# A change to a kernel

A Trainium2 kernel in raw Bass. Each change is traced through the code before it is run; then its result is given, and at the end why.

## The inputs

From the reference program:

~~~python
kernel_name = 'mk_adj_ffn_d1_adj_r2_56a2d4'
~~~

The reference program's inputs, by name, type and shape:

~~~text
x: float32 [8, 1024, 128]
adj: float32 [8, 1024, 1024]
nodemask: float32 [8, 1024]
L0_gnn_weight: float32 [5, 128, 128]
L0_gnn_w_ih: float32 [384, 128]
L0_gnn_w_hh: float32 [384, 128]
L0_gnn_b_ih: float32 [384]
L0_gnn_b_hh: float32 [384]
L0_ffn_Wr: float32 [128, 8]
L0_ffn_br: float32 [8]
L0_ffn_W1: float32 [8, 128, 256]
L0_ffn_b1: float32 [8, 256]
L0_ffn_W2: float32 [8, 256, 128]
L0_ffn_b2: float32 [8, 128]
L0_ffn_gamma: float32 [128]
L0_ffn_beta: float32 [128]
~~~

## The kernel

This version passes the check below. Parts that the changes do not touch are left out, as marked.

~~~python
from contextlib import ExitStack
import concourse.bass as bass
from concourse import mybir
ALU = mybir.AluOpType
ACT = mybir.ActivationFunctionType
F32 = mybir.dt.float32
F32R = mybir.dt.float32r
U8 = mybir.dt.uint8
U32 = mybir.dt.uint32
AX_X = mybir.AxisListType.X
P = 128
LN_EPS = 1e-5
TOP_K = 2
# ... lines 14 to 16 left out
def build_gnn_ffn(nc, x, adj, nodemask, gnn_w, w_ih, w_hh, b_ih, b_hh, Wr, br, W1, b1, W2, b2, gamma, beta, out):
    B, N, D = x.shape
    LAYERS = gnn_w.shape[0]
    E, _, F = W1.shape
    KB = N // P
    HW = N // 2
    HK = KB // 2
    G = 3 * D
    PAIRS = B // 2
# ... lines 26 to 29 left out
    FB = F // P
    UNITS = 2 * TOP_K * FB
    CAPACITY = float(-(-B * N * 5 // (4 * E)))
    assert D == P and HW == 512 and CHUNKS == SLOTS * (LAYERS - 1) and FB == 2 and UNITS == 8 and PAIRS >= 2
    wc_dram = nc.dram_tensor("wc_dram", [LAYERS, P, 2 * G], F32, kind="Internal").ap()
    x1_dram = nc.dram_tensor("x1_dram", [B, N, D], F32, kind="Internal").ap()
    z_dram = nc.dram_tensor("z_dram", [B, N, D], F32, kind="Internal").ap()
    def batch(t, b):
        return t.rearrange("b (k p) d -> b p k d", p=P)[b]
    adj_rows = adj.rearrange("b i j -> (b i) j")
    with ExitStack() as whole:
        def alloc_in(stack, space):
            return lambda name, shape, dt=F32: stack.enter_context(space(name, shape, dt))
        def sem_in(stack):
            return lambda name: stack.enter_context(nc.semaphore(name))
        sb = alloc_in(whole, nc.sbuf_tensor)
        sem = sem_in(whole)
# ... lines 47 to 52 stand in the diff
            eng.sem_inc(waits_passed, 1)
        def token_stats(dve, blocks, src, stat6, mv, step_sem, step, done_sem):
            if not (isinstance(step, int) and step == 1):
                dve.wait_ge(done_sem, step - 1)
            for k in range(blocks):
                ins = nc.vector.bn_stats(stat6[:, k, :], src[:, k, :])
            ins.then_inc(step_sem, 1)
            dve.wait_ge(step_sem, step)
            detach(dve)
            for k in range(blocks):
                ins = nc.vector.bn_aggr(mv[:, k, :], stat6[:, k, :])
            ins.then_inc(done_sem, 1)
        def inverse_deviation(pool, mv, rstd, stats_sem, stats_count, step_sem, step, done_sem):
            pool.wait_ge(stats_sem, stats_count)
            detach(pool)
            blocks = mv.shape[1]
            nc.gpsimd.tensor_scalar(rstd[:, 0:blocks], mv[:, :, 1], LN_EPS, None, ALU.add).then_inc(step_sem, 1)
            pool.wait_ge(step_sem, step)
            nc.gpsimd.tensor_tensor(rstd[:, 0:blocks], rstd[:, 0:blocks], neg_half[:, 0:blocks], ALU.pow).then_inc(done_sem, 1)
# ... lines 72 to 83 left out
        with ExitStack() as phase1:
            sb = alloc_in(phase1, nc.sbuf_tensor)
            sem = sem_in(phase1)
# ... lines 87 to 91 left out
            hT = [sb(f"hT{n}", [P, N]) for n in range(2)]
            hT_hi = [sb(f"hT_hi{n}", [P, N], F32R) for n in range(2)]
            hT_lo = [sb(f"hT_lo{n}", [P, N], F32R) for n in range(2)]
            nat_hi = [sb(f"nat_hi{n}", [P, KB, D], F32R) for n in range(2)]
# ... lines 96 to 103 stand in the diff
            gate_z = [sb(f"gate_z{h}", [P, HW]) for h in range(2)]
# ... lines 105 to 111 stand in the diff
            rstd_first = sb("rstd_first", [P, KB])
            a_first = [exact(a_next[:, 4 * r:4 * r + 4, :]).rearrange("p c n -> p (c n)") for r in range(4)] + [a_raw[:, r] for r in range(2)]
# ... lines 114 to 118 left out
            stats_step, stats_done, norm_step = sem("stats_step"), sem("stats_done"), sem("norm_step")
            ln1_done = [sem(f"ln1_done{n}") for n in range(2)]
            xbuf_loaded = [sem(f"xbuf_loaded{n}") for n in range(2)]
            def compare_first(c):
                nc.vector.tensor_scalar(a_mat[c // KB][:, c % KB, :], a_first[c % 6], 0.0, None, ALU.not_equal).then_inc(a_compared, 1)
            with ExitStack() as stage0:
# ... lines 125 to 139 left out
                def _(sp):
                    sp.dma_start(w_ih_nat[:], w_ih.rearrange("(g p) d -> p g d", p=P)).then_inc(w_loaded, 16)
                    sp.dma_start(w_hh_nat[:], w_hh.rearrange("(g p) d -> p g d", p=P)).then_inc(w_loaded, 16)
                    sp.dma_start(w_nat[:], gnn_w.rearrange("l d e -> d l e")).then_inc(w_loaded, 16)
                    for lane in range(2):
                        sp.dma_start(xn[lane][:], batch(x, lane)).then_inc(x_loaded[lane], 16)
                    for c in range(CHUNKS - 2):
                        if c >= 6:
                            sp.wait_ge(a_compared, c - 5)
                        sp.dma_start(a_first[c % 6], adj_rows[c * P:(c + 1) * P, :]).then_inc(first_loaded[c % 6], 16)
                @block.scalar
                def _(act):
                    act.dma_start(mask_nat[:], nodemask.rearrange("b (k p) -> (b k) p", p=P)).then_inc(mask_loaded, 16)
                    with nc.allow_non_contiguous_dma(reason="384 bias values, one per partition"):
                        act.dma_start(bias_ih[:], b_ih.rearrange("(g p) -> p g", p=P)).then_inc(bias_loaded, 16)
                        act.dma_start(bias_hh[:], b_hh.rearrange("(g p) -> p g", p=P)).then_inc(bias_loaded, 16)
                    act.wait_ge(transposed, 2)
                    nc.scalar.activation(w_hhT[:, 0:G], ps_hh[:], ACT.Copy).then_inc(hi_done, 1)
                    for n in range(LAYERS):
                        act.wait_ge(wc_done, n + 1)
                        nc.scalar.activation(wc_split[n][:, 0:G], ps_wc[n % 2][:], ACT.Copy).then_inc(hi_done, 1)
                        act.wait_ge(wc_lo_done, n + 1)
                        if n == 0:
                            nc.scalar.activation(w_cur[1][:], w_cur[0][:], ACT.Copy).then_inc(w_cur_loaded[1], 16)
                            act.sem_inc(w_cur_loaded[0], 16)
                        act.dma_start(wc_dram[n], exact(wc_split[n])).then_inc(wc_stored, 16)
                @block.gpsimd
# ... lines 167 to 176 stand in the diff
                @block.tensor
                def _(pe):
# ... lines 179 to 230 left out
            with ExitStack() as stage1:
                ps1, sem = alloc_in(stage1, nc.psum_tensor), sem_in(stage1)
                ps_agg = [ps1(f"ps_agg{h}", [P, HW]) for h in range(2)]
# ... lines 234 to 244 left out
                hT_hi_done = [sem(f"hT_hi_done{n}") for n in range(2)]
# ... lines 246 to 251 stand in the diff
                def hblocks(h):
                    return slice(h * HK, (h + 1) * HK)
# ... lines 254 to 258 left out
                def _(sp):
# ... lines 260 to 292 left out
                            weights(1, 0, S_PAIR * (p + 1))
# ... lines 294 to 306 stand in the diff
                        pool.dma_start(batch(x1_dram, b), xbuf[lane][:]).then_inc(x1z_stored, 16)
                        norm_apply(pool, KB, xbuf[lane], z_nat, mv2[lane], rstd, stats_done, number + 1,
# ... lines 309 to 311 left out
                        pool.dma_start(batch(z_dram, b), z_nat[:]).then_inc(x1z_stored, 16)
                        nc.gpsimd.tensor_tensor(z_fold[:], z_nat[:, 0:HK, :], z_nat[:, HK:KB, :], ALU.add).then_inc(fold_step, 1)
                        pool.wait_ge(fold_step, 3 * b + 1)
                        nc.gpsimd.tensor_tensor(z_fold[:, 0:2, :], z_fold[:, 0:2, :], z_fold[:, 2:4, :], ALU.add).then_inc(fold_step, 1)
                        pool.wait_ge(fold_step, 3 * b + 2)
# ... lines 317 to 324 stand in the diff
                    with pool.Fori(0, PAIRS - 1) as p:
                        for lane in range(2):
                            number = 4 * p + 2 + lane
                            norm_apply(pool, KB, xn[lane], xn[lane], mv1[lane], rstd, stats_done, number + 1,
# ... lines 329 to 337 stand in the diff
                        for k in range(HK):
                            tr = nc.tensor.transpose(ps_t[h][:, k * P:(k + 1) * P], xn[lane][:, h * HK + k, :], ident[:])
# ... lines 340 to 386 left out
                    def slot(p, l, q, edge="", last=False):
# ... lines 388 to 391 left out
                        def turn_result():
# ... lines 393 to 401 left out
                            if edge == "tail" and q == 3:
                                if last:
                                    pe.wait_ge(x1_done, 4 * p + 1)
# ... lines 405 to 411 stand in the diff
                            pe.wait_ge(ln1_done[1], p + 1)
# ... lines 413 to 419 left out
                        if edge == "tail" and q >= 2 and not last:
                            pe.wait_ge(x1_done, 4 * p - 1 + q)
# ... lines 422 to 444 left out
                    with pe.Fori(0, PAIRS - 1) as p:
                        pair(p, False)
# ... lines 447 to 454 stand in the diff
                        nc.scalar.activation(nat_hi[lane][:, hblocks(h), :], xn[lane][:, hblocks(h), :],
# ... lines 456 to 526 left out
                def _(dve):
# ... lines 528 to 530 left out
                    def new_x_features(lane, h, n):
                        dve.wait_ge(hT_hi_done[lane], 2 * n + 2)
                        nc.vector.tensor_tensor(hT_lo[lane][:, half(h)], ps_t[h][:], exact(hT_hi[lane][:, half(h)]),
                                                ALU.subtract).then_inc(hT_ready[lane], 1)
                    def final_state(p, lane, h):
                        if h == 0:
                            dve.wait_ge(xbuf_loaded[lane], 16 * p + 16)
                            detach(dve)
                        for k in range(HK):
                            x_block = xbuf[lane][:, h * HK + k, :]
                            ins = nc.vector.scalar_tensor_tensor(x_block, ps_t[h][:, k * P:(k + 1) * P],
# ... lines 542 to 547 stand in the diff
                        lane, h = q // 2, q % 2
                        before_lane, before_h = before(q)
                        at_start = isinstance(p, int) and p == 0 and edge == "head"
                        if not (edge == "tail" and q == 3 and last):
# ... lines 552 to 557 stand in the diff
                        dve.wait_ge(in_mm, s + 1)
                        dve.wait_ge(cand_done, s + 1)
                        nc.vector.tensor_tensor(cand[h][:], ps_in[:], cand[h][:], ALU.add).then_inc(pre_done, 1)
# ... lines 561 to 579 left out
                        if edge == "tail" and not last:
                            dve.wait_ge(agg_done, 4 * t + 2 * lane + 2)
                            nc.vector.tensor_copy(a_mat[lane][:, 4 * h + 2:4 * h + 4, :],
                                                  a_next[:, KB * lane + 4 * h + 2:KB * lane + 4 * h + 4, :]).then_inc(a_dve[lane], 1)
# ... lines 584 to 593 stand in the diff
                            dve.wait_ge(x1_done, 4 * p)
                            token_stats(dve, KB, xbuf[1], stat6, mv2[1], stats_step, 4 * p + 2, stats_done)
                        dve.wait_ge(n_act, s + 1)
                        nc.vector.tensor_tensor(diff[:], hT[lane][:, half(h)], cand[h][:], ALU.subtract).then_inc(diff_done, 1)
                        dve.wait_ge(z_act, s + 1)
                        dve.wait_ge(diff_done, s + 1)
                        nc.vector.tensor_tensor(gate_z[h][:], gate_z[h][:], diff[:], ALU.mult).then_inc(zd_done, 1)
                        dve.wait_ge(zd_done, s + 1)
                        nc.vector.tensor_tensor(hT[lane][:, half(h)], cand[h][:], gate_z[h][:], ALU.add).then_inc(h_done, 1)
# ... lines 603 to 624 left out
                    for c in range(KB, CHUNKS):
# ... lines 626 to 629 left out
                        if c == KB + 3:
                            dve.wait_ge(agg_hi_done, 1)
                            nc.vector.tensor_tensor(agg_lo[0][:], ps_agg[0][:], exact(agg_hi[0][:]), ALU.subtract).then_inc(agg_split, 1)
# ... lines 633 to 637 left out
                    with dve.Fori(0, PAIRS - 1) as p:
                        pair(p, False)
# ... lines 640 to 649 stand in the diff
            w_raw = [sb(f"w_raw{i}", [P, TOP_K, 2 * F]) for i in range(2)]
            w_hi = [sb(f"w_hi{i}", [P, TOP_K, 2 * F], F32R) for i in range(2)]
            w_lo = [sb(f"w_lo{i}", [P, TOP_K, 2 * F], F32R) for i in range(2)]
            z_in = [sb(f"z_in{i}", [P, KB, D]) for i in range(2)]
            z_res = [sb(f"z_res{i}", [P, KB, D]) for i in range(2)]
            x_res = [sb(f"x_res{i}", [P, KB, D]) for i in range(2)]
# ... lines 656 to 664 left out
            b1_sel = sb("b1_sel", [P, FB, C])
            b2_mix = sb("b2_mix", [P, B])
            top_w_all = sb("top_w_all", [P, C])
            gamma_all, beta_all = sb("gamma_all", [P, D]), sb("beta_all", [P, D])
            expert_row = sb("expert_row", [1, C], U32)
# ... lines 670 to 803 stand in the diff
            w_raw_loaded = [sem(f"w_raw_loaded{i}") for i in range(2)]
# ... lines 805 to 808 left out
            y_mm, y_copied, yt_done, res_added, res_step, res_stats = (
# ... lines 810 to 815 stand in the diff
            def following(bt):
# ... lines 817 to 825 left out
            def hblocks(h):
                return slice(h * HK, (h + 1) * HK)
# ... lines 828 to 841 left out
            def _(sp):
# ... lines 843 to 849 left out
                def refill(bt):
# ... lines 851 to 856 left out
                    sp.dma_start(z_in[parity][:], batch(z_dram, number(bt) + 2)).then_inc(z_in_loaded[parity], 16)
                def store(bt, h):
                    sp.wait_ge(out_step, 4 * (2 * number(bt) + h) + 4)
                    sp.dma_start(batch(out, number(bt))[:, hblocks(h), :], res[h][:]).then_inc(out_stored[h], 16)
                def residuals(bt):
# ... lines 862 to 873 stand in the diff
                        refill((i + 1, parity))
# ... lines 875 to 885 left out
            def _(pool):
                def split_first_weights(bt):
                    parity = bt[1]
                    for k in range(TOP_K):
                        pool.wait_ge(w_hi_done, 2 * number(bt) + k + 1)
                        nc.gpsimd.tensor_tensor(w_lo[parity][:, k, 0:F], w_raw[parity][:, k, 0:F], exact(w_hi[parity][:, k, 0:F]),
                                                ALU.subtract).then_inc(w1_split, 1)
                def finish(bt, h):
# ... lines 894 to 897 left out
                    inverse_deviation(pool, mvb[h], rstdb[h], res_stats, n + 1, out_step, 4 * n + 1, rstd_done)
                    pool.wait_ge(x_res_loaded[parity], 16 * i + 16)
                    nc.gpsimd.tensor_tensor(x_half, x_half, beta_all[:].unsqueeze(1).to_broadcast(shape), ALU.add).then_inc(out_step, 1)
                    pool.wait_ge(out_normed, n + 1)
# ... lines 902 to 907 stand in the diff
                    for parity in range(2):
# ... lines 909 to 915 left out
            def _(pe):
# ... lines 917 to 943 left out
                def second_product(bt, u):
# ... lines 945 to 951 left out
                    mm = nc.tensor.matmul(ps_y[h][:], w_l, g_hi[u % 4][:], start=False, stop=(u % 4 == 3))
                    if u % 4 == 3:
                        mm.then_inc(y_mm, 1)
                def step(bt, u, last):
                    if not (last and u + 3 >= UNITS):
                        first_product(*ahead(bt, u, 3))
                    second_product(bt, u)
                    if u == 1 and not is_first(bt):
                        features_to_tokens(previous(bt), 1)
                    if u == 2 and not last:
                        tokens_to_features(following(bt), 0)
                    if u == 5:
# ... lines 964 to 970 stand in the diff
                first_product((0, 0), 2)
# ... lines 972 to 974 left out
            def _(act):
                def round_tokens(bt, h):
                    act.wait_ge(zt_done, 2 * number(bt) + h + 1)
                    nc.scalar.activation(zT_hi[:, half(h)], ps_zt[:], ACT.Copy).then_inc(zt_hi_done, 1)
                def copy_mixture(bt, h):
                    act.wait_ge(y_mm, 2 * number(bt) + h + 1)
                    detach(act)
                    nc.scalar.activation(yT[h][:], ps_y[h][:], ACT.Identity,
                                         bias=b2_mix[:, bass.ds(number(bt), 1)]).then_inc(y_copied, 1)
# ... lines 984 to 1002 left out
                def step(bt, u, last):
                    if not (last and u + 2 >= UNITS):
                        activate(*ahead(bt, u, 2))
                    if u == 0 and not is_first(bt):
                        copy_mixture(previous(bt), 1)
                    if u in (1, 2) and not last:
                        round_weights(following(bt), u - 1)
                    if u == 3 and not last:
                        round_tokens(following(bt), 0)
                    if u == 4:
# ... lines 1013 to 1021 stand in the diff
                steps(act, step)
                copy_mixture(LAST_BATCH, 1)
            @block.vector
            def _(dve):
                def split_tokens(bt, h):
                    dve.wait_ge(zt_hi_done, 2 * number(bt) + h + 1)
                    nc.vector.tensor_tensor(zT_lo[:, half(h)], ps_zt[:], exact(zT_hi[:, half(h)]), ALU.subtract).then_inc(zt_split, 1)
# ... lines 1029 to 1056 left out
                def step(bt, u, last):
# ... lines 1058 to 1067 left out
                    if u == 3 and not last:
                        split_tokens(following(bt), 0)
                    if u == 6:
# ... lines 1071 to 1079 stand in the diff
                steps(dve, step)
                apply_norm(LAST_BATCH, 0)
# ... lines 1082 to 1099 left out
~~~

## The check

Each version is built for the chip and then run in the instruction-level simulator with its race detector on. The run must end, and the outputs must be finite and agree with the reference within bounds. A version can fail by a data race, a semaphore race, a deadlock, NaN or inf, wrong values, a read of memory that it has not written, or a refusal by the build. The simulator fills memory that was never written with NaN and refuses most reads of bytes that still belong to an earlier tile.

## Change 1, to the kernel above

~~~diff
--- before.py
+++ after.py
@@ -47,6 +47,18 @@
         ident = sb("ident", [P, P])
         zsum = sb("zsum", [P, B, D])
         neg_half = sb("neg_half", [P, KB])
+        ones, minus_ones = sb("ones", [P, P]), sb("minus_ones", [P, P])
+        iota_e = sb("iota_e", [B, E])
+        xbuf = [sb(f"xbuf{n}", [P, KB, D]) for n in range(2)]
+        xn = [sb(f"xn{n}", [P, KB, D]) for n in range(2)]
+        mv2 = [sb(f"mv2_{n}", [P, KB, 2]) for n in range(2)]
+        rstd_last = [sb(f"rstd_last{n}", [P, KB]) for n in range(2)]
+        mean_rstd = [sb(f"mean_rstd{n}", [P, KB]) for n in range(2)]
+        sumT = sb("sumT", [P, B])
+        Wr_sb, br_row = sb("Wr_sb", [P, E]), sb("br_row", [1, E])
+        b1_sb, b2_sb = sb("b1_sb", [E, F]), sb("b2_sb", [E, D])
+        gb_row = sb("gb_row", [1, 2, D])
+        params_loaded, wr_scaled = sem("params_loaded"), sem("wr_scaled")
         ident_zero, ident_ready, consts_ready = sem("ident_zero"), sem("ident_ready"), sem("consts_ready")
         waits_passed = sem("waits_passed")
         def detach(eng):
@@ -96,8 +108,6 @@
             nat_lo = [sb(f"nat_lo{n}", [P, KB, D], F32R) for n in range(2)]
             agg_hi = [sb(f"agg_hi{h}", [P, HW], F32R) for h in range(2)]
             agg_lo = [sb(f"agg_lo{h}", [P, HW], F32R) for h in range(2)]
-            xbuf = [sb(f"xbuf{n}", [P, KB, D]) for n in range(2)]
-            xn = [sb(f"xn{n}", [P, KB, D]) for n in range(2)]
             z_nat = sb("z_nat", [P, KB, D])
             z_fold = sb("z_fold", [P, HK, D])
             cand = [sb(f"cand{h}", [P, HW]) for h in range(2)]
@@ -105,7 +115,6 @@
             diff = sb("diff", [P, HW])
             stat6 = sb("stat6", [P, KB, 6])
             mv1 = [sb(f"mv1_{n}", [P, KB, 2]) for n in range(2)]
-            mv2 = [sb(f"mv2_{n}", [P, KB, 2]) for n in range(2)]
             rstd = sb("rstd", [P, KB])
             bias_ih, bias_hh, bias_rz = sb("bias_ih", [P, 3]), sb("bias_hh", [P, 3]), sb("bias_rz", [P, 2])
             mask_tok = sb("mask_tok", [P, B * KB])
@@ -167,10 +176,14 @@
                 def _(pool):
                     nc.gpsimd.memset(ident[:], 0.0).then_inc(ident_zero, 1)
                     nc.gpsimd.memset(neg_half[:], -0.5).then_inc(consts_ready, 1)
+                    nc.gpsimd.memset(ones[:], 1.0).then_inc(consts_ready, 1)
+                    nc.gpsimd.memset(minus_ones[:], -1.0).then_inc(consts_ready, 1)
+                    nc.gpsimd.iota(iota_e[:], pattern=[[1, E]], base=0, channel_multiplier=0,
+                                   allow_small_or_imprecise_dtypes=True).then_inc(consts_ready, 1)
                     pool.wait_ge(ident_zero, 1)
                     nc.gpsimd.affine_select(out=ident[:], in_=ident[:], compare_op=ALU.not_equal, fill=1.0, base=0,
                                             pattern=[[-1, P]], channel_multiplier=1).then_inc(ident_ready, 1)
-                    pool.wait_ge(consts_ready, 1)
+                    pool.wait_ge(consts_ready, 4)
                     inverse_deviation(pool, mv1[0], rstd_first, stats_done, 1, norm_step, 1, norm_step)
                     norm_apply(pool, KB, xn[1], xn[1], mv1[1], rstd, stats_done, 2, norm_step, 3, ln1_done[1])
                     pool.wait_ge(ln1_done[1], 1)
@@ -246,6 +259,8 @@
                 hT_ready = [sem(f"hT_ready{n}") for n in range(2)]
                 x1_done, ln2_done, fold_step = sem("x1_done"), sem("ln2_done"), sem("fold_step")
                 x1z_stored = sem("x1z_stored")
+                last_stat_step, last_stats, last_step = sem("last_stat_step"), sem("last_stats"), sem("last_step")
+                sums_done, sums_copied, x_last_stored = sem("sums_done"), sem("sums_copied"), sem("x_last_stored")
                 block = stage1.enter_context(nc.Block())
                 def half(h):
                     return slice(h * HW, (h + 1) * HW)
@@ -294,13 +309,21 @@
                     for c in range(CHUNKS - 2, CHUNKS):
                         sp.wait_ge(a_compared, c - 5)
                         sp.dma_start(a_first[c % 6], adj_rows[c * P:(c + 1) * P, :]).then_inc(first_loaded[c % 6], 16)
+                    for dst, src in ((Wr_sb[:], Wr), (br_row[:], br.rearrange("(o e) -> o e", o=1)), (b1_sb[:], b1), (b2_sb[:], b2),
+                                     (gb_row[:, 0, :], gamma.rearrange("(o d) -> o d", o=1)),
+                                     (gb_row[:, 1, :], beta.rearrange("(o d) -> o d", o=1))):
+                        sp.dma_start(dst, src).then_inc(params_loaded, 16)
                     sp.wait_ge(wc_stored, 16 * LAYERS)
                     with sp.Fori(0, PAIRS - 1) as p:
                         pair(p, False)
                     pair(PAIRS - 1, True)
+                    for lane in range(2):
+                        sp.wait_ge(x1_done, 4 * (PAIRS - 1) + 2 * lane + 2)
+                        sp.dma_start(batch(x1_dram, B - 2 + lane), xbuf[lane][:]).then_inc(x_last_stored, 16)
+                    sp.wait_ge(x_last_stored, 32)
                 @block.gpsimd
                 def _(pool):
-                    def norm_out(p, lane, number, last):
+                    def norm_out(p, lane, number):
                         b = 2 * p + lane
                         pool.wait_ge(x1_done, 2 * b + 2)
                         detach(pool)
@@ -317,8 +340,7 @@
                         nc.gpsimd.tensor_tensor(zsum[:, b, :], z_fold[:, 0, :], z_fold[:, 1, :], ALU.add).then_inc(fold_step, 1)
                         pool.wait_ge(x1z_stored, 32 * b + 32)
                         pool.wait_ge(fold_step, 3 * b + 3)
-                        if not last:
-                            pool.dma_start(xbuf[lane][:], batch(x, b + 2)).then_inc(xbuf_loaded[lane], 16)
+                        pool.dma_start(xbuf[lane][:], batch(x, b + 2)).then_inc(xbuf_loaded[lane], 16)
                     pool.wait_ge(first_loaded[(CHUNKS - 1) % 6], 16 * ((CHUNKS - 1) // 6 + 1))
                     for lane in range(2):
                         pool.dma_start(xbuf[lane][:], batch(x, lane)).then_inc(xbuf_loaded[lane], 16)
@@ -329,9 +351,16 @@
                                        norm_step, 2 * number + 1, ln1_done[lane])
                             pool.wait_ge(ln1_done[lane], p + 2)
                         for lane in range(2):
-                            norm_out(p, lane, 4 * p + 4 + lane, False)
-                    for lane in range(2):
-                        norm_out(PAIRS - 1, lane, 4 * PAIRS - 2 + lane, True)
+                            norm_out(p, lane, 4 * p + 4 + lane)
+                    pool.wait_ge(params_loaded, 96)
+                    nc.gpsimd.tensor_scalar(Wr_sb[:], Wr_sb[:], 1.0 / N, None, ALU.mult).then_inc(wr_scaled, 1)
+                    for n in range(4):
+                        lane, h = n // 2, n % 2
+                        inverse_deviation(pool, mv2[lane][:, hblocks(h), :], rstd_last[lane][:, hblocks(h)], last_stats, n + 1,
+                                          last_step, 3 * n + 1, last_step)
+                        pool.wait_ge(last_step, 3 * n + 2)
+                        nc.gpsimd.tensor_tensor(mean_rstd[lane][:, hblocks(h)], mv2[lane][:, hblocks(h), 0],
+                                                rstd_last[lane][:, hblocks(h)], ALU.mult).then_inc(last_step, 1)
                 @block.tensor
                 def _(pe):
                     def x_to_features(lane, h):
@@ -405,7 +434,11 @@
                                 else:
                                     pe.wait_ge(hT_ready[0], 2 * t + 3)
                             state_to_tokens(s, q)
-                        gates(s, t, q, very_first, turn_result)
+                        if last and edge == "tail" and q == 3:
+                            gates(s, t, q, False, lambda: None)
+                            turn_result()
+                        else:
+                            gates(s, t, q, very_first, turn_result)
                         if edge == "head" and q < 2:
                             if not (isinstance(p, int) and p == 0):
                                 pe.wait_ge(x1_done, 4 * p - 1 + q)
@@ -447,8 +480,25 @@
                         slot(p + 1, 0, 0, "head")
                         slot(p + 1, 0, 1, "head")
                     pair(PAIRS - 1, True)
+                    ps_sums = ps_agg[0]
+                    pe.wait_ge(fold_step, 3 * (B - 2))
+                    pe.wait_ge(consts_ready, 4)
+                    for b in range(B - 2):
+                        mm = nc.tensor.matmul(ps_sums[:, b:b + 1], zsum[:, b, :], ones[:, 0:1], start=True, stop=True)
+                    mm.then_inc(sums_done, 1)
                     pe.wait_ge(x1_done, 4 * PAIRS - 2)
                     state_to_tokens(S_PAIR * PAIRS, 0)
+                    for lane in range(2):
+                        col = B * (lane + 1)
+                        for k in range(KB):
+                            if k % HK == 0:
+                                pe.wait_ge(last_step, 3 * (2 * lane + k // HK) + 3)
+                            nc.tensor.matmul(ps_sums[:, col:col + 1], xbuf[lane][:, k, :], rstd_last[lane][:, k:k + 1],
+                                             start=(k == 0), stop=(k == KB - 1))
+                        for h in range(2):
+                            mm = nc.tensor.matmul(ps_sums[:, col + 1:col + 1 + HK], minus_ones[:], mean_rstd[lane][:, hblocks(h)],
+                                                  start=(h == 0), stop=(h == 1))
+                        mm.then_inc(sums_done, 1)
                 @block.scalar
                 def _(act):
                     def new_x_tokens(lane, h):
@@ -542,6 +592,11 @@
                                                                  mask_tok[:, bass.ds((2 * p + lane) * KB + h * HK + k, 1)],
                                                                  x_block, ALU.mult, ALU.add)
                         ins.then_inc(x1_done, 1)
+                    def half_stats(n):
+                        lane, h = n // 2, n % 2
+                        dve.wait_ge(x1_done, 4 * (PAIRS - 1) + n + 1)
+                        token_stats(dve, HK, xbuf[lane][:, hblocks(h), :], stat6, mv2[lane][:, hblocks(h), :],
+                                    last_stat_step, n + 1, last_stats)
                     def slot(p, l, q, edge="", last=False):
                         t = LAYERS * p + l
                         s = SLOTS * t + q
@@ -552,6 +607,9 @@
                             dve.wait_ge(agg_hi_done, s + 2)
                             nc.vector.tensor_tensor(agg_lo[1 - h][:], ps_agg[1 - h][:], exact(agg_hi[1 - h][:]),
                                                     ALU.subtract).then_inc(agg_split, 1)
+                        if edge == "tail" and q == 2 and last:
+                            dve.wait_ge(stats_done, 4 * PAIRS - 2)
+                            half_stats(0)
                         dve.wait_ge(r_act, s + 1)
                         dve.wait_ge(hn_mm, s + 1)
                         nc.vector.scalar_tensor_tensor(cand[h][:], ps_hn[:], bias_hh[:, 2:3], cand[h][:], ALU.add, ALU.mult).then_inc(cand_done, 1)
@@ -584,10 +642,9 @@
                         if edge == "" and isinstance(l, int) and not last:
                             dve.wait_ge(xn_loaded[h], 16 * p + 16)
                             token_stats(dve, KB, xn[h], stat6, mv1[h], stats_step, 4 * p + 3 + h, stats_done)
-                        if edge == "tail" and q == 3:
-                            number = 4 * p + (2 if last else 4)
+                        if edge == "tail" and q == 3 and not last:
                             dve.wait_ge(x1_done, 4 * p + 2)
-                            token_stats(dve, KB, xbuf[0], stat6, mv2[0], stats_step, number + 1, stats_done)
+                            token_stats(dve, KB, xbuf[0], stat6, mv2[0], stats_step, 4 * p + 5, stats_done)
                         if edge == "head" and q == 1 and not at_start:
                             for n in range(2):
                                 dve.wait_ge(a_act[n], 2 * p)
@@ -640,10 +697,16 @@
                         slot(p + 1, 0, 0, "head")
                         slot(p + 1, 0, 1, "head")
                     pair(PAIRS - 1, True)
+                    half_stats(1)
+                    half_stats(2)
                     dve.wait_ge(trans_done, S_PAIR * PAIRS)
                     final_state(PAIRS - 1, 1, 1)
-                    dve.wait_ge(x1_done, 4 * PAIRS)
-                    token_stats(dve, KB, xbuf[1], stat6, mv2[1], stats_step, 4 * PAIRS, stats_done)
+                    half_stats(3)
+                    dve.wait_ge(sums_done, 1)
+                    nc.vector.tensor_copy(sumT[:, 0:B - 2], ps_agg[0][:, 0:B - 2]).then_inc(sums_copied, 1)
+                    dve.wait_ge(sums_done, 3)
+                    nc.vector.tensor_reduce(sumT[:, B - 2:B], ps_agg[0][:, B:3 * B].rearrange("p (l c) -> p l c", c=B)[:, :, 0:HK + 1],
+                                            AX_X, ALU.add).then_inc(sums_copied, 1)
         with ExitStack() as phase2:
             sb, ps, sem = alloc_in(phase2, nc.sbuf_tensor), alloc_in(phase2, nc.psum_tensor), sem_in(phase2)
             C = B * TOP_K
@@ -670,134 +733,17 @@
             z_in_loaded = [sem(f"z_in_loaded{i}") for i in range(2)]
             z_res_loaded = [sem(f"z_res_loaded{i}") for i in range(2)]
             x_res_loaded = [sem(f"x_res_loaded{i}") for i in range(2)]
-            row_loaded = sem("row_loaded")
-            with ExitStack() as routing:
-                sbr, psr, semr = alloc_in(routing, nc.sbuf_tensor), alloc_in(routing, nc.psum_tensor), sem_in(routing)
-                Wr_sb, br_row = sbr("Wr_sb", [P, E]), sbr("br_row", [1, E])
-                b1_sb, b2_sb = sbr("b1_sb", [E, F]), sbr("b2_sb", [E, D])
-                gb_row = sbr("gb_row", [1, 2, D])
-                ones = sbr("ones", [E, P])
-                mean_w = sbr("mean_w", [P, 1])
-                meanT = sbr("meanT", [P, B])
-                iota_e = sbr("iota_e", [B, E])
-                logits, rw, rw2, e2 = (sbr(n, [B, E]) for n in ("logits", "rw", "rw2", "e2"))
-                peak, total, inv_total = sbr("peak", [B, 4]), sbr("total", [B, 4]), sbr("inv_total", [B, 4])
-                load, over, quot = (sbr(n, [B, E]) for n in ("load", "over", "quot"))
-                top, top_i, top_f = sbr("top", [B, 8]), sbr("top_i", [B, 8], U32), sbr("top_f", [B, 8])
-                onehot, w_dense = sbr("onehot", [B, TOP_K, E]), sbr("w_dense", [B, E])
-                top_e, top_w = sbr("top_e", [B, TOP_K]), sbr("top_w", [B, TOP_K])
-                w_diag = sbr("w_diag", [B, TOP_K, B])
-                oh_T, wd_T = sbr("oh_T", [E, C]), sbr("wd_T", [E, B])
-                ps_mean, ps_small = psr("ps_mean", [P, B]), psr("ps_small", [P, 512])
-                ps_load, ps_t8 = psr("ps_load", [P, 512]), psr("ps_t8", [P, 512])
-                ps_sel, ps_bc = psr("ps_sel", [P, 512]), psr("ps_bc", [P, 512])
-                params_loaded = semr("params_loaded")
-                pe_step, act_step, dve_step, pool_step = (semr(n) for n in ("pe_step", "act_step", "dve_step", "pool_step"))
-                block = routing.enter_context(nc.Block())
-                @block.sync
-                def _(sp):
-                    for dst, src in ((Wr_sb[:], Wr), (br_row[:], br.rearrange("(o e) -> o e", o=1)), (b1_sb[:], b1), (b2_sb[:], b2),
-                                     (gb_row[:, 0, :], gamma.rearrange("(o d) -> o d", o=1)),
-                                     (gb_row[:, 1, :], beta.rearrange("(o d) -> o d", o=1))):
-                        sp.dma_start(dst, src).then_inc(params_loaded, 16)
-                    for i in range(2):
-                        sp.dma_start(z_in[i][:], batch(z_dram, i)).then_inc(z_in_loaded[i], 16)
-                    for i in range(2):
-                        sp.dma_start(z_res[i][:], batch(z_dram, i)).then_inc(z_res_loaded[i], 16)
-                        sp.dma_start(x_res[i][:], batch(x1_dram, i)).then_inc(x_res_loaded[i], 16)
-                    sp.wait_ge(dve_step, 17)
-                    for k in range(TOP_K):
-                        sp.dma_start(expert_row[:, k * B:(k + 1) * B].rearrange("o (b c) -> o b c", c=1),
-                                     top_i[:, k:k + 1]).then_inc(row_loaded, 16)
-                    sp.wait_ge(row_loaded, 16 * TOP_K)
-                @block.gpsimd
-                def _(pool):
-                    nc.gpsimd.memset(mean_w[:], 1.0 / N).then_inc(pool_step, 1)
-                    nc.gpsimd.memset(ones[:], 1.0).then_inc(pool_step, 1)
-                    nc.gpsimd.iota(iota_e[:], pattern=[[1, E]], base=0, channel_multiplier=0,
-                                   allow_small_or_imprecise_dtypes=True).then_inc(pool_step, 1)
-                @block.tensor
-                def _(pe):
-                    pe.wait_ge(pool_step, 3)
-                    for b in range(B):
-                        mm = nc.tensor.matmul(ps_mean[:, b:b + 1], zsum[:, b, :], mean_w[:], start=True, stop=True)
-                    mm.then_inc(pe_step, 1)
-                    pe.wait_ge(params_loaded, 96)
-                    nc.tensor.matmul(ps_bc[:, 256:384], ones[0:1, :], gb_row[:, 0, :], start=True, stop=True)
-                    nc.tensor.matmul(ps_bc[:, 384:512], ones[0:1, :], gb_row[:, 1, :], start=True, stop=True).then_inc(pe_step, 1)
-                    pe.wait_ge(dve_step, 1)
-                    nc.tensor.matmul(ps_small[0:B, 0:E], meanT[:], Wr_sb[:], start=True, stop=False)
-                    nc.tensor.matmul(ps_small[0:B, 0:E], ones[0:1, 0:B], br_row[:], start=False, stop=True).then_inc(pe_step, 1)
-                    pe.wait_ge(dve_step, 5)
-                    nc.tensor.matmul(ps_load[0:B, 0:E], ones[:, 0:B], rw[:], start=True, stop=True).then_inc(pe_step, 1)
-                    pe.wait_ge(dve_step, 25)
-                    for k in range(TOP_K):
-                        nc.tensor.transpose(ps_t8[0:E, k * B:(k + 1) * B], onehot[:, k, :], ident[0:B, 0:B])
-                    nc.tensor.transpose(ps_t8[0:E, C:C + B], w_dense[:], ident[0:B, 0:B]).then_inc(pe_step, 1)
-                    pe.wait_ge(dve_step, 27)
-                    for f in range(FB):
-                        nc.tensor.matmul(ps_sel[:, f * C:(f + 1) * C], b1_sb[:, f * P:(f + 1) * P], oh_T[:], start=True, stop=True)
-                    nc.tensor.matmul(ps_sel[:, FB * C:FB * C + B], b2_sb[:], wd_T[:], start=True, stop=True)
-                    nc.tensor.matmul(ps_bc[:, 0:C], ones[:], w_diag[:].rearrange("b k c -> b (k c)"), start=True,
-                                     stop=True).then_inc(pe_step, 1)
-                @block.scalar
-                def _(act):
-                    act.wait_ge(dve_step, 3)
-                    nc.scalar.activation(rw[:], logits[:], ACT.Exp, bias=peak[:, 0:1], accum_out=total[:, 0:1]).then_inc(act_step, 1)
-                    act.wait_ge(dve_step, 13)
-                    nc.scalar.activation(e2[:], rw2[:], ACT.Exp, bias=peak[:, 1:2], accum_out=total[:, 1:2]).then_inc(act_step, 1)
-                    act.wait_ge(dve_step, 18)
-                    nc.scalar.activation(top_e[:], top[:, 0:TOP_K], ACT.Exp, bias=peak[:, 2:3], accum_out=total[:, 2:3]).then_inc(act_step, 1)
-                @block.vector
-                def _(dve):
-                    def step(ins, n):
-                        ins.then_inc(dve_step, 1)
-                        dve.wait_ge(dve_step, n)
-                    dve.wait_ge(pe_step, 1)
-                    step(nc.vector.tensor_copy(meanT[:], ps_mean[:]), 1)
-                    dve.wait_ge(pe_step, 3)
-                    step(nc.vector.tensor_copy(logits[:], ps_small[0:B, 0:E]), 2)
-                    step(nc.vector.tensor_reduce(peak[:, 0:1], logits[:], AX_X, ALU.max, negate=True), 3)
-                    dve.wait_ge(act_step, 1)
-                    step(nc.vector.reciprocal(inv_total[:, 0:1], total[:, 0:1]), 4)
-                    step(nc.vector.tensor_scalar(rw[:], rw[:], inv_total[:, 0:1], None, ALU.mult), 5)
-                    dve.wait_ge(pe_step, 4)
-                    step(nc.vector.tensor_scalar(load[:], ps_load[0:B, 0:E], float(N), CAPACITY, ALU.mult, ALU.max), 6)
-                    step(nc.vector.reciprocal(quot[:], load[:]), 7)
-                    step(nc.vector.tensor_scalar(over[:], load[:], CAPACITY, None, ALU.is_gt), 8)
-                    step(nc.vector.scalar_tensor_tensor(quot[:], quot[:], CAPACITY, over[:], ALU.mult, ALU.mult), 9)
-                    step(nc.vector.tensor_scalar(over[:], over[:], -1.0, 1.0, ALU.mult, ALU.add), 10)
-                    step(nc.vector.tensor_tensor(quot[:], quot[:], over[:], ALU.add), 11)
-                    step(nc.vector.tensor_tensor(rw2[:], rw[:], quot[:], ALU.mult), 12)
-                    step(nc.vector.tensor_reduce(peak[:, 1:2], rw2[:], AX_X, ALU.max, negate=True), 13)
-                    dve.wait_ge(act_step, 2)
-                    step(nc.vector.reciprocal(inv_total[:, 1:2], total[:, 1:2]), 14)
-                    step(nc.vector.tensor_scalar(rw2[:], e2[:], inv_total[:, 1:2], None, ALU.mult), 15)
-                    step(nc.vector.max(top[:], rw2[:]), 16)
-                    step(nc.vector.max_index(top_i[:], top[:], rw2[:]), 17)
-                    step(nc.vector.tensor_scalar(peak[:, 2:3], top[:, 0:1], -1.0, None, ALU.mult), 18)
-                    step(nc.vector.tensor_copy(top_f[:], top_i[:]), 19)
-                    dve.wait_ge(act_step, 3)
-                    step(nc.vector.reciprocal(inv_total[:, 2:3], total[:, 2:3]), 20)
-                    step(nc.vector.tensor_scalar(top_w[:], top_e[:], inv_total[:, 2:3], None, ALU.mult), 21)
-                    dve.wait_ge(pool_step, 3)
-                    for k in range(TOP_K):
-                        ins = nc.vector.tensor_scalar(onehot[:, k, :], iota_e[:], top_f[:, k:k + 1], None, ALU.is_equal)
-                    step(ins, 22)
-                    for k in range(TOP_K):
-                        ins = nc.vector.tensor_scalar(w_diag[:, k, :], ident[0:B, 0:B], top_w[:, k:k + 1], None, ALU.mult)
-                    step(ins, 23)
-                    step(nc.vector.tensor_scalar(w_dense[:], onehot[:, 0, :], top_w[:, 0:1], None, ALU.mult), 24)
-                    step(nc.vector.scalar_tensor_tensor(w_dense[:], onehot[:, 1, :], top_w[:, 1:2], w_dense[:], ALU.mult, ALU.add), 25)
-                    dve.wait_ge(pe_step, 5)
-                    step(nc.vector.tensor_copy(oh_T[:], ps_t8[0:E, 0:C]), 26)
-                    step(nc.vector.tensor_copy(wd_T[:], ps_t8[0:E, C:C + B]), 27)
-                    dve.wait_ge(pe_step, 6)
-                    nc.vector.tensor_copy(b1_sel[:].rearrange("p f c -> p (f c)"), ps_sel[:, 0:FB * C])
-                    nc.vector.tensor_copy(b2_mix[:], ps_sel[:, FB * C:FB * C + B])
-                    nc.vector.tensor_copy(top_w_all[:], ps_bc[:, 0:C])
-                    nc.vector.tensor_copy(gamma_all[:], ps_bc[:, 256:384])
-                    step(nc.vector.tensor_copy(beta_all[:], ps_bc[:, 384:512]), 28)
+            logit_max, total, inv_total = (sb(n, [B, 3]) for n in ("logit_max", "total", "inv_total"))
+            rw, rw2, e2, quot = (sb(n, [B, E]) for n in ("rw", "rw2", "e2", "quot"))
+            top, top_i, top_f = sb("top", [B, 8]), sb("top_i", [B, 8], U32), sb("top_f", [B, 8])
+            onehot, w_dense = sb("onehot", [B, TOP_K, E]), sb("w_dense", [B, E])
+            top_e, top_w = sb("top_e", [B, TOP_K]), sb("top_w", [B, TOP_K])
+            w_diag = sb("w_diag", [B, TOP_K, B])
+            oh_T, wd_T = sb("oh_T", [E, C]), sb("wd_T", [E, B])
+            warm = sb("warm", [1, 1])
+            pe_step, act_step, dve_step = (sem(n) for n in ("pe_step", "act_step", "dve_step"))
+            z_last_done = [sem(f"z_last_done{n}") for n in range(2)]
+            z_last_stored = sem("z_last_stored")
             ps_l1 = [ps(f"ps_l1_{i}", [P, HW]) for i in range(4)]
             ps_y = [ps(f"ps_y{h}", [P, HW]) for h in range(2)]
             ps_zt, ps_yt = ps("ps_zt", [P, HW]), ps("ps_yt", [P, HW])
@@ -810,6 +756,8 @@
                 sem(n) for n in ("y_mm", "y_copied", "yt_done", "res_added", "res_step", "res_stats"))
             out_step, rstd_done, out_normed = sem("out_step"), sem("rstd_done"), sem("out_normed")
             out_stored = [sem(f"out_stored{h}") for h in range(2)]
+            ps_logits, ps_load, ps_rows, ps_t8 = (ps_l1[i] for i in range(4))
+            ps_sel, ps_bc = ps_y
             block = phase2.enter_context(nc.Block())
             def number(bt):
                 return 2 * bt[0] + bt[1]
@@ -862,12 +810,22 @@
                     parity = bt[1]
                     sp.dma_start(z_res[parity][:], batch(z_dram, number(bt) + 2)).then_inc(z_res_loaded[parity], 16)
                     sp.dma_start(x_res[parity][:], batch(x1_dram, number(bt) + 2)).then_inc(x_res_loaded[parity], 16)
+                for i in range(2):
+                    sp.dma_start(z_in[i][:], batch(z_dram, i)).then_inc(z_in_loaded[i], 16)
+                for i in range(2):
+                    sp.dma_start(z_res[i][:], batch(z_dram, i)).then_inc(z_res_loaded[i], 16)
+                    sp.dma_start(x_res[i][:], batch(x1_dram, i)).then_inc(x_res_loaded[i], 16)
                 for h in range(2):
                     sp.sem_inc(out_stored[h], 16)
+                sp.wait_ge(dve_step, 14)
                 gather((0, 0))
                 gather((0, 1))
+                for n in (1, 0):
+                    sp.wait_ge(z_last_done[n], 1)
+                    sp.dma_start(batch(z_dram, B - 2 + n), xn[n][:]).then_inc(z_last_stored, 16)
                 refill((0, 0))
                 refill((0, 1))
+                sp.wait_ge(z_last_stored, 32)
                 with sp.Fori(0, B // 2 - 2) as i:
                     for parity in range(2):
                         store((i, parity), 0)
@@ -902,6 +860,10 @@
                     nc.gpsimd.tensor_tensor(res[h][:], res[h][:], gamma_all[:].unsqueeze(1).to_broadcast(shape), ALU.mult).then_inc(out_step, 1)
                     pool.wait_ge(out_step, 4 * n + 3)
                     nc.gpsimd.tensor_tensor(res[h][:], res[h][:], x_half, ALU.add).then_inc(out_step, 1)
+                for k in range(KB):
+                    ins = nc.gpsimd.tensor_scalar(xn[0][:, k, :], xbuf[0][:, k, :], mv2[0][:, k, 0:1], rstd_last[0][:, k:k + 1],
+                                                  ALU.subtract, ALU.mult)
+                ins.then_inc(z_last_done[0], 1)
                 split_first_weights((0, 0))
                 split_first_weights((0, 1))
                 with pool.Fori(0, B // 2 - 1) as i:
@@ -964,7 +926,28 @@
                         features_to_tokens(bt, 0)
                     if u == 6 and not last:
                         tokens_to_features(following(bt), 1)
+                pe.wait_ge(wr_scaled, 1)
+                nc.tensor.matmul(ps_logits[0:B, 0:E], sumT[:], Wr_sb[:], start=True, stop=False)
+                nc.tensor.matmul(ps_logits[0:B, 0:E], ones[0:1, 0:B], br_row[:], start=False, stop=True).then_inc(pe_step, 1)
+                nc.tensor.matmul(ps_bc[:, 256:384], ones[0:1, :], gb_row[:, 0, :], start=True, stop=True)
+                nc.tensor.matmul(ps_bc[:, 384:512], ones[0:1, :], gb_row[:, 1, :], start=True, stop=True).then_inc(pe_step, 1)
+                pe.wait_ge(dve_step, 3)
+                nc.tensor.matmul(ps_load[0:B, 0:E], ones[0:B, 0:B], rw[:], start=True, stop=True).then_inc(pe_step, 1)
                 tokens_to_features((0, 0), 0)
+                pe.wait_ge(dve_step, 12)
+                for k in range(TOP_K):
+                    mm = nc.tensor.matmul(ps_rows[0:1, k * B:(k + 1) * B], top_f[:, k:k + 1], ident[0:B, 0:B], start=True, stop=True)
+                mm.then_inc(pe_step, 1)
+                pe.wait_ge(dve_step, 20)
+                for k in range(TOP_K):
+                    nc.tensor.transpose(ps_t8[0:E, k * B:(k + 1) * B], onehot[:, k, :], ident[0:B, 0:B])
+                nc.tensor.transpose(ps_t8[0:E, C:C + B], w_dense[:], ident[0:B, 0:B]).then_inc(pe_step, 1)
+                nc.tensor.matmul(ps_bc[:, 0:C], ones[0:B, :], w_diag[:].rearrange("b k c -> b (k c)"), start=True, stop=True)
+                pe.wait_ge(dve_step, 22)
+                for f in range(FB):
+                    nc.tensor.matmul(ps_sel[:, f * C:(f + 1) * C], b1_sb[:, f * P:(f + 1) * P], oh_T[:], start=True, stop=True)
+                nc.tensor.matmul(ps_sel[:, FB * C:FB * C + B], b2_sb[:], wd_T[:], start=True, stop=True).then_inc(pe_step, 1)
+                pe.wait_ge(dve_step, 23)
                 first_product((0, 0), 0)
                 first_product((0, 0), 1)
                 tokens_to_features((0, 0), 1)
@@ -1013,9 +996,18 @@
                         copy_mixture(bt, 0)
                     if u == 7 and not last:
                         round_tokens(following(bt), 1)
+                act.wait_ge(dve_step, 1)
+                nc.scalar.activation(rw[:], ps_logits[0:B, 0:E], ACT.Exp, bias=logit_max[:, 0:1],
+                                     accum_out=total[:, 0:1]).then_inc(act_step, 1)
+                round_tokens((0, 0), 0)
+                act.wait_ge(dve_step, 7)
+                nc.scalar.activation(e2[:], rw2[:], ACT.Exp, bias=logit_max[:, 1:2], accum_out=total[:, 1:2]).then_inc(act_step, 1)
+                act.wait_ge(dve_step, 13)
+                nc.scalar.activation(top_e[:], top[:, 0:TOP_K], ACT.Exp, bias=logit_max[:, 2:3], accum_out=total[:, 2:3]).then_inc(act_step, 1)
+                nc.scalar.activation(warm[:], ones[0:1, 0:1], ACT.Gelu).then_inc(act_step, 1)
+                act.wait_ge(dve_step, 23)
                 for k in range(TOP_K):
                     round_weights((0, 0), k)
-                round_tokens((0, 0), 0)
                 activate((0, 0), 0)
                 round_tokens((0, 0), 1)
                 activate((0, 0), 1)
@@ -1071,9 +1063,60 @@
                         add_residual(bt, 0)
                     if u == 7 and not last:
                         split_tokens(following(bt), 1)
+                def step_done(ins, n):
+                    ins.then_inc(dve_step, 1)
+                    dve.wait_ge(dve_step, n)
+                def last_z(blocks):
+                    for k in blocks:
+                        ins = nc.vector.tensor_scalar(xn[1][:, k, :], xbuf[1][:, k, :], mv2[1][:, k, 0:1], rstd_last[1][:, k:k + 1],
+                                                      ALU.subtract, ALU.mult)
+                    return ins
+                dve.wait_ge(pe_step, 1)
+                step_done(nc.vector.tensor_reduce(logit_max[:, 0:1], ps_logits[0:B, 0:E], AX_X, ALU.max, negate=True), 1)
+                last_z(range(0, 2))
+                dve.wait_ge(act_step, 1)
+                step_done(nc.vector.reciprocal(inv_total[:, 0:1], total[:, 0:1]), 2)
+                step_done(nc.vector.tensor_scalar(rw[:], rw[:], inv_total[:, 0:1], None, ALU.mult), 3)
+                last_z(range(2, 3))
+                dve.wait_ge(pe_step, 3)
+                step_done(nc.vector.reciprocal(quot[:], ps_load[0:B, 0:E]), 4)
+                step_done(nc.vector.tensor_scalar(quot[:], quot[:], CAPACITY / N, 1.0, ALU.mult, ALU.min), 5)
+                step_done(nc.vector.tensor_tensor(rw2[:], rw[:], quot[:], ALU.mult), 6)
+                step_done(nc.vector.tensor_reduce(logit_max[:, 1:2], rw2[:], AX_X, ALU.max, negate=True), 7)
+                split_tokens((0, 0), 0)
+                dve.wait_ge(act_step, 2)
+                step_done(nc.vector.reciprocal(inv_total[:, 1:2], total[:, 1:2]), 8)
+                step_done(nc.vector.tensor_scalar(rw2[:], e2[:], inv_total[:, 1:2], None, ALU.mult), 9)
+                step_done(nc.vector.max(top[:], rw2[:]), 10)
+                step_done(nc.vector.max_index(top_i[:], top[:], rw2[:]), 11)
+                step_done(nc.vector.tensor_copy(top_f[:], top_i[:]), 12)
+                step_done(nc.vector.tensor_scalar(logit_max[:, 2:3], top[:, 0:1], -1.0, None, ALU.mult), 13)
+                dve.wait_ge(pe_step, 4)
+                step_done(nc.vector.tensor_copy(expert_row[:], ps_rows[0:1, 0:C]), 14)
+                dve.wait_ge(act_step, 3)
+                step_done(nc.vector.reciprocal(inv_total[:, 2:3], total[:, 2:3]), 15)
+                step_done(nc.vector.tensor_scalar(top_w[:], top_e[:], inv_total[:, 2:3], None, ALU.mult), 16)
+                for k in range(TOP_K):
+                    ins = nc.vector.tensor_scalar(onehot[:, k, :], iota_e[:], top_f[:, k:k + 1], None, ALU.is_equal)
+                step_done(ins, 17)
+                for k in range(TOP_K):
+                    ins = nc.vector.tensor_scalar(w_diag[:, k, :], ident[0:B, 0:B], top_w[:, k:k + 1], None, ALU.mult)
+                step_done(ins, 18)
+                step_done(nc.vector.tensor_scalar(w_dense[:], onehot[:, 0, :], top_w[:, 0:1], None, ALU.mult), 19)
+                step_done(nc.vector.scalar_tensor_tensor(w_dense[:], onehot[:, 1, :], top_w[:, 1:2], w_dense[:], ALU.mult, ALU.add), 20)
+                last_z(range(3, 5))
+                dve.wait_ge(pe_step, 5)
+                step_done(nc.vector.tensor_copy(oh_T[:], ps_t8[0:E, 0:C]), 21)
+                step_done(nc.vector.tensor_copy(wd_T[:], ps_t8[0:E, C:C + B]), 22)
+                last_z(range(5, KB)).then_inc(z_last_done[1], 1)
+                dve.wait_ge(pe_step, 6)
+                nc.vector.tensor_copy(b1_sel[:].rearrange("p f c -> p (f c)"), ps_sel[:, 0:FB * C])
+                nc.vector.tensor_copy(b2_mix[:], ps_sel[:, FB * C:FB * C + B])
+                nc.vector.tensor_copy(top_w_all[:], ps_bc[:, 0:C])
+                nc.vector.tensor_copy(gamma_all[:], ps_bc[:, 256:384])
+                step_done(nc.vector.tensor_copy(beta_all[:], ps_bc[:, 384:512]), 23)
                 for k in range(TOP_K):
                     split_second_weights((0, 0), k)
-                split_tokens((0, 0), 0)
                 split_activations((0, 0), 0)
                 split_tokens((0, 0), 1)
                 split_activations((0, 0), 1)
~~~

### Trace

1. Hunks in order.
- Whole scope gains `ones`, `minus_ones`, `iota_e`, `xbuf`, `xn`, `mv2`, `rstd_last`, `mean_rstd`, `sumT`, the parameter tiles, `params_loaded`, `wr_scaled`; the next two hunks drop the phase-1 copies.
- Stage-0 pool: three more constants, wait on `consts_ready` 1→4.
- Stage 1: six new semaphores.
- sp: parameter loads; last-pair stores to `x1_dram`.
- pool: `norm_out` loses `last`; new tail scales `Wr_sb`, writes `rstd_last`, `mean_rstd`.
- pe: last slot reordered; column sums into `ps_agg[0]`.
- dve: `half_stats(0..3)`; `sumT` read from `ps_agg[0]`.
- Routing block removed, spread over phase-2 engines with `ps_l1[0..3]`, `ps_y[0..1]` as aliases; `z_last_done`, `z_last_stored`; the first `round_tokens`, `split_tokens` moved earlier.

2. Sizes. N=1024, KB=8, HK=4. The old `ones[:, 0:B]` of shape `[E, B]` contracts with `rw` `[B, E]`, so B=E. `max` yields 8 and `ps_t8`, which suggests B=8, PAIRS=4; numbers below use that.

3. `consts_ready` totals 4; pool waits 4, pe waits 4 before `ones`. `iota_e` is read only in phase 2, a later block. Closed.

4. `last_step`. Trip n: `inverse_deviation` increments to 3n+1, waits 3n+1, increments to 3n+2; the wait for 3n+2 precedes `mean_rstd`, giving 3n+3. n=0: 1,2,3; n=3: 10,11,12. pe waits 3,6,9,12 at (lane 0,k 0), (0,4), (1,0), (1,4). `mean_rstd` of both halves is read after the k=4 wait. The counts agree.

5. `half_stats` and `stat6`. n waits `x1_done` 13,14,15,16; `x1_done` ends at 16. Step 1 skips the wait on `done_sem`, hence `dve.wait_ge(stats_done, 4 * PAIRS - 2)` = 14. Stats calls: 2 in stage 0, 4 per loop trip times 3, total 14; reached. Later steps wait `last_stats` n. `mv2[0]` is overwritten: its last reader is pool's `norm_out(2, 0)`; lines that order this (309 to 311) are left out, but `final_state` waits `xbuf_loaded` 16·3+16 = 64, whose fourth DMA pool issues at the end of that `norm_out`. This closes it, for lane 1 alike.

6. Does the first group of sums overwrite `ps_agg[0]` too early? It has waits on `fold_step` 18 and `consts_ready` only. Readers of `ps_agg[0]`: the ACT copy to `agg_hi[0]` and the DVE subtract into `agg_lo[0]`. The last aggregation is consumed in tail slot q=2 (`1 - h` = 1) and, for `ps_agg[0]`, in q=1. The gates of slot q=2 read `agg_lo[0]` and so must wait on `agg_split`; those lines are left out. The Trainium skill, "PSUM — Partial Sum Buffer", states that matmuls start and complete in program order, so sums issued after that wait come after the readers. No fault shown here.

7. Later groups into the same bank. `sums_done` becomes 1 after columns 0..5. dve runs `dve.wait_ge(sums_done, 1)` and `tensor_copy(sumT[:, 0:B - 2], ps_agg[0][:, 0:B - 2])` after `half_stats(3)`. pe writes columns 8, 9..12 (lane 0) after `last_step` 3 and 6, and 16, 17..20 (lane 1) after 9 and 12. `ps_agg[0]` is `[128, 512]` fp32, one 2 KiB bank, all four quadrants used by both. Question: does anything order this copy against those matmuls?
- The pe waits are `fold_step`, `consts_ready`, `x1_done`, `last_step`, and whatever `state_to_tokens` holds. `sums_copied` is incremented twice and no printed line waits on it.
- `last_step` 12 derives from `last_stats` 4, incremented by the last `bn_aggr` of `half_stats(3)`, which precedes the copy on dve. It says nothing of the copy.
- The copy waits `sums_done` 1 only; the lane-1 group increments it to 3 later.
So the copy and the lane-1 matmuls for k=4..7 and `minus_ones` are both released by the end of `half_stats(3)` with no edge between them. The same skill page states that two engines on one bank and quadrant collide even on disjoint columns, and warns to guard by bank, not by address. In time the short copy most likely ends before pool finishes its three steps, and the bytes are disjoint; but the pair is unordered on every schedule. Whether the detector flags disjoint columns of a bank, the Trainium skill does not say; the check lists a PSUM bank conflict as a race.

8. Written-bits in that bank. Lane 0: `start=(k == 0)` clears the bank, k=1..7 add into column 8; then `start=(h == 0)` clears bits, not data, and columns 9..12 accumulate over h. Groups are sequential, so none is cut. The reduce reads `[8:24]` as two rows of 8, columns 0..4 each: 8..12 and 16..20, all written. Value: Σ x·rstd − Σ mean·rstd = Σ z. Correct; it waits `sums_done` 3.

9. sp tail. Stores wait `x1_done` 14 and 16, read `xbuf` beside other readers only, and end on `x_last_stored` 32. `params_loaded` 6×16 = 96 matches pool's wait; `Wr_sb` scaled by 1/N replaces `mean_w`.

10. Phase-2 counts. `pe_step`: logits 1, gamma/beta 2, load 3, rows 4, transposes 5, select 6; dve waits 1,3,4,5,6. `act_step` waits 1,2,3. `dve_step` waits 1,3,7,12,13,14,20,22,23 name the right producers. Cycle? act's `round_tokens((0,0),0)` needs `tokens_to_features`, after pe's wait on `dve_step` 3, which needs `act_step` 1, issued earlier. `split_tokens` follows step 7 and needs that act copy, which precedes act's wait on 7. No cycle.

11. Phase-2 banks. `ps_logits`: dve reads, then act after `dve_step` 1. `ps_bc`: written before `pe_step` 2 and 6, read after 6; the uncounted `w_diag` matmul completes before the select group. `first_product` follows `dve_step` 23. `ps_t8` is read after 5 while pe writes `ps_y[1]`, another bank. All ordered.

12. Values and operands. min(CAPACITY/(N·load), 1) equals the old capacity factor. `ps_rows` puts index k·B+b, as the old DMA did. Writing `expert_row` as U32 from fp32 small integers is exact. Pool touches SBUF only. `z_dram` batches 6, 7 are first read at `number(bt) + 2` = 6, after `sp.wait_ge(z_last_stored, 32)`. `last_z` writes disjoint blocks; its final increment is on the last instruction of a FIFO queue.

13. Space. Phase 1 grows about 3.3 KiB per partition, phase 2 about 16 KiB for `xbuf`, `xn`; totals cannot be formed. PSUM in phase 2 stays 8 banks.

14. Weighing. Counts, values and phase 2 close. The one open pair is step 7: a VectorE read and TensorE writes in the bank of `ps_agg[0]`, unordered on every schedule, with no wait on `sums_copied`. Space refusal and the unseen ordering of step 6 are only possible. The forecast is a PSUM bank race; if the detector goes by bytes, the version would pass.

Verdict before the run: it fails with a data race (chance of passing: 42 in 100).

### Result

The version failed with a data race.

~~~text
PsumBankConflict: PSUM bank conflict (core 0): DVE READ(ps_agg0) and the earlier PE WRITE(ps_agg0) both use PSUM bank 0, partitions 0-31, and nothing orders them: the earlier instruction is PE instruction #3141 and engine DVE is only synchronized with PE instructions through #3127.
Prior Instruction I-2121 :  PE Matmult out=[dt.float32@ps_agg0_set+16:[[512, 128], [1, 1]]] in=[dt.float32@rstd_last1_set+3:[[8, 128], [1, 1]], dt.float32@xbuf1_set+384:[[1024, 128], [1, 128]]] start_tensor_calc=False stop_tensor_calc=False tile_size=(128, 128) tile_position=(0, 0) 
Current Instruction I-3584 : DVE TensorCopy wait:S[sums_done]>=1 out=[dt.float32@sumT_set:[[8, 128], [1, 6]]] in=[dt.float32@ps_agg0_set:[[512, 128], [1, 6]]]  update:S[sums_copied]++1
~~~

## Trying a fix

Step 7 found it: I-3584 is the `sumT[:, 0:B - 2]` copy, released by `sums_done` 1; I-2121, PE #3141, is the lane 1, k=3 product (column 16, `xbuf1` offset 384) in that bank. Nothing waits on `sums_copied`, so PE must wait for the copy before either lane's group.

~~~diff
--- before.py
+++ after.py
@@ -489,4 +489,5 @@
                     pe.wait_ge(x1_done, 4 * PAIRS - 2)
                     state_to_tokens(S_PAIR * PAIRS, 0)
+                    pe.wait_ge(sums_copied, 1)
                     for lane in range(2):
                         col = B * (lane + 1)
@@ -701,8 +702,8 @@
                     half_stats(2)
                     dve.wait_ge(trans_done, S_PAIR * PAIRS)
+                    dve.wait_ge(sums_done, 1)
+                    nc.vector.tensor_copy(sumT[:, 0:B - 2], ps_agg[0][:, 0:B - 2]).then_inc(sums_copied, 1)
                     final_state(PAIRS - 1, 1, 1)
                     half_stats(3)
-                    dve.wait_ge(sums_done, 1)
-                    nc.vector.tensor_copy(sumT[:, 0:B - 2], ps_agg[0][:, 0:B - 2]).then_inc(sums_copied, 1)
                     dve.wait_ge(sums_done, 3)
                     nc.vector.tensor_reduce(sumT[:, B - 2:B], ps_agg[0][:, B:3 * B].rearrange("p (l c) -> p l c", c=B)[:, :, 0:HK + 1],
~~~

The copy now ends before any lane product starts, and the reduce still waits for `sums_done` 3. No cycle appears: PE issues the first sums and the last transposes before its new wait, and the moved copy precedes `final_state`. The second increment of `sums_copied` follows that wait through `sums_done`. No space is added. What remains is a second fault in phase 2, which this message could have hidden; its printed counts close, so a pass is likely. Chance of passing: 82 in 100.

The patched version passed the check.

The pass bears out the order: the new wait on `sums_copied` covers both lanes' groups. It cures the fault; the patched version was not run on a chip. "PE must wait" is too strong, since a separate bank would also do. `final_state` and `half_stats(3)` now wait behind `sums_done` 1. The moved copy is not proven necessary. "No cycle appears" rested in part on the body of `state_to_tokens`, which is left out; the pass settles it; "Nothing waits" holds for printed lines only.

## Why change 1 failed

The deciding rule stands in the message and in the Trainium skill, "PSUM — Partial Sum Buffer": accesses by two engines to one bank and quadrant must be ordered, even at disjoint columns. Before the change, `ps_mean` held only the column sums, and all of them came before `pe_step` 1, which the copy awaited. A chip is exposed too: an overlap raises `PSUM_COLLISION` and the reader may get wrong data (not run).

The trace in hindsight. The forecast of a bank race was right, and step 7 decided it. It singled out the lane-1 matmuls "for k=4..7 and `minus_ones`", which was too narrow: the k=3 matmul is released earlier, by `last_step` 9, and the lane-0 group is just as unordered against the copy. Step 13 undercounts the growth of phase 1: the new tiles add 3840 bytes per partition, 3.75 KiB, not about 3.3 KiB. Step 7 also says that the check lists a PSUM bank conflict as a race, but the printed check names only a data race and a semaphore race; the result is what shows that a bank conflict counts as a data race. The result settles the doubt of steps 7 and 14: the detector flags disjoint columns of one bank. It confirms B=8, a guess in step 2, since the copy has 6 columns. Steps 5, 6 and 13 rested on left-out lines or on totals that could not be formed; the patched version keeps the `mv2` overwrite, the space and all the sums in `ps_agg[0]`, and the check accepted them.

To carry over. When several matmul groups are packed into columns of one PSUM bank and an engine reads an early group, check that every later matmul into that bank that shares a 32-partition quadrant with the read is ordered against it, before or after. Disjoint columns do not separate them; list each later matmul with the wait that releases it.
